# A change to a kernel

A Trainium2 kernel in raw Bass. Each change is traced through the code before it is run; then its result is given, and at the end why.

## The inputs

The reference program's inputs, by name, type and shape:

~~~text
L0_attn_x: float32 [4, 512, 512]
L0_attn_in_proj_w: float32 [2048, 512]
L0_attn_conv_w: float32 [1024, 4]
L0_attn_conv_b: float32 [1024]
L0_attn_x_proj_w: float32 [1296, 1024]
L0_attn_dt_proj_w: float32 [16, 16]
L0_attn_dt_proj_b: float32 [16]
L0_attn_A_log: float32 [16]
L0_attn_D: float32 [16]
L0_attn_out_proj_w: float32 [512, 1024]
L0_ffn_Wr: float32 [16, 512]
L0_ffn_br: float32 [16]
L0_ffn_W1: float32 [2048, 512]
L0_ffn_W2: float32 [512, 2048]
L1_attn_w_qkv: float32 [1536, 512]
L1_attn_w_proj: float32 [512, 512]
L1_attn_b_proj: float32 [512]
L1_ffn_Wg: float32 [8, 512, 512]
L1_ffn_Wu: float32 [8, 512, 512]
L1_ffn_Wd: float32 [8, 512, 512]
L1_ffn_Ga: float32 [2, 512, 64]
L1_ffn_Gb: float32 [2, 64, 512]
L1_ffn_Ua: float32 [2, 512, 64]
L1_ffn_Ub: float32 [2, 64, 512]
L1_ffn_Da: float32 [2, 512, 64]
L1_ffn_Db: float32 [2, 64, 512]
L1_ffn_Wr: float32 [512, 8]
L1_ffn_temperature: float32 [1]
~~~

## The kernel

This version passes the check below. Parts that the changes do not touch are left out, as marked.

~~~python
import math
from contextlib import ExitStack
import concourse.bass as bass
from concourse import mybir
F32 = mybir.dt.float32
F32R = mybir.dt.float32r
ALU = mybir.AluOpType
ACT = mybir.ActivationFunctionType
AX_X = mybir.AxisListType.X
P = 128
NB, SEQ, DM = 4, 512, 512
TOK = NB * SEQ
NCH = TOK // P
CPB = SEQ // P
KT = DM // P
DI = 2 * DM
IT = DI // P
NH, HD = 16, 64
NS = 128
TAPS = 4
EPS = 1e-5
XC = DI + NH + 2 * NS
class Kit:
    def __init__(self, nc, ctx, tag):
        self.nc, self.ctx, self.tag, self.sems = nc, ctx, tag, []
        ctx.callback(self.close)
    def sb(self, name, shape, dt=F32):
        return self.ctx.enter_context(self.nc.sbuf_tensor(f"{self.tag}_{name}", shape, dt))
    def ps(self, name, shape):
        return self.ctx.enter_context(self.nc.psum_tensor(f"{self.tag}_{name}", shape, F32))
    def sem(self, name):
        self.sems.append(self.nc.alloc_semaphore(f"{self.tag}_{name}"))
        return self.sems[-1]
    def close(self):
        self.nc.clear_and_free_semaphores(self.sems)
        self.nc.all_engine_barrier()
    def block(self):
        return self.ctx.enter_context(self.nc.Block())
class Chain:
    def __init__(self, eng, sem, per):
        self.eng, self.sem, self.per, self.base, self.k = eng, sem, per, 0, 0
# ... lines 42 to 52 left out
def raw(ap):
    return ap.bitcast(F32)
def product(pe, out, lhs, rhs, first=True, last=True):
# ... lines 56 to 65 left out
def inverse_deviation(nc, pool, mv, rstd, const, s_mv, s_eps, s_rstd, n):
    pool.wait_ge(s_mv, n)
    nc.gpsimd.tensor_tensor(rstd, mv[:, 1:2], const[:, 0:1], ALU.add).then_inc(s_eps, 1)
    pool.wait_ge(s_eps, n)
    nc.gpsimd.tensor_tensor(rstd, rstd, const[:, 1:2], ALU.pow).then_inc(s_rstd, 1)
# ... lines 71 to 75 left out
class Map:
    def __init__(self, nc, tag, pos):
        self.nc, self.tag, self.pos = nc, tag, pos
    def sb(self, name, shape, dt=F32):
        size = 4 * math.prod(shape[1:])
        line = 128 if size >= 2048 else 32
# ... lines 82 to 88 stand in the diff
        GRP = 4
        TPG = MT // GRP
        BC = NH + 2 * NS
# ... lines 92 to 108 stand in the diff
        at_wh = lay.pos
        w_hi = lay.sb("w_hi", [P, GRP, KT, TPG * P], F32R)
# ... lines 111 to 113 left out
        conv = lay.sb("conv", [P, 2, SEQ])
        out_hi, out_lo = (lay.sb(n, [P, 2, SEQ], F32R) for n in ("out_hi", "out_lo"))
        out_z = lay.sb("out_z", [P, 2, SEQ])
        at_end = lay.pos
        cw = lay.sb("cw", [P, IT, TAPS])
        cb = lay.sb("cb", [P, IT])
        assert max(lay.pos, at_end + 4 * DM) <= nc.sbuf_top, (lay.pos, at_end + 4 * DM, nc.sbuf_top)
# ... lines 121 to 127 stand in the diff
        places += [(at_wh + 4 * KB * i, at_wl + 4 * KB * i) for i in range(3)]
        wx_hi = [nc.alloc_sbuf_tensor_at(f"mix_wx_hi{i}", [P, DI], F32R, offset=a) for i, (a, _) in enumerate(places)]
        wx_lo = [nc.alloc_sbuf_tensor_at(f"mix_wx_lo{i}", [P, DI], F32R, offset=b) for i, (_, b) in enumerate(places)]
        wx_raw = {i: nc.alloc_sbuf_tensor_at(f"mix_wx_raw{i}", [P, DI], F32, offset=places[i][1]) for i in IN_PLACE}
        lay.pos = at_raw
        wb_hi, wb_lo = (lay.sb(n, [P, IT, BC], F32R) for n in ("wb_hi", "wb_lo"))
        lay.pos = at_wh + 16 * KB
# ... lines 135 to 137 left out
        lay.pos = at_xh + 20 * KB
# ... lines 139 to 141 left out
        lay.pos = at_xl + 20 * KB
# ... lines 143 to 152 left out
        stats, mv = lay.sb("stats", [P, 6]), lay.sb("mv", [P, 2])
        rstd, const = lay.sb("rstd", [P, 1]), lay.sb("const", [P, 2])
        assert lay.pos <= at_xl + 24 * KB
        lay.pos = at_wh + 12 * KB
# ... lines 157 to 160 left out
        lay.pos = at_wl + 12 * KB
        z_raw = lay.sb("z_raw", [P, IT, P])
        lay.pos = at_xh + 24 * KB
        x1 = lay.sb("x1", [P, 2, IT, P], F32R)
        lay.pos = at_xl + 24 * KB
        xf, state = lay.sb("xf", [P, NH, HD]), lay.sb("state", [P, NH, HD])
        lay.pos = at_out
        st_hi, st_lo = lay.sb("st_hi", [P, NH, HD], F32R), lay.sb("st_lo", [P, NH, HD], F32R)
        g_hi = lay.sb("g_hi", [P, IT, P], F32R)
        g_lo, g_f = (nc.alloc_sbuf_tensor_at(f"mix_{n}", [P, IT, P], dt, offset=at_out + 12 * KB)
                     for n, dt in (("g_lo", F32R), ("g_f", F32)))
        lay.pos = at_end
        rr = lay.sb("rr", [P, DM])
        xin = (x0, x1)
        dtw = wdt[0:NH, DI:DI + NH]
# ... lines 176 to 185 stand in the diff
        wo_part = lambda w, i: w[:, 2 * i:2 * i + 2].rearrange("p k n -> p (k n)")
        tp = k.ps("tp", [P, 4, 512])
        acc = k.ps("acc", [P, 4, 512])
        pa, pb, pc, psm = (tp[:, i] for i in range(4))
        pd = acc
        BCT, CT, CB = psm[:, 0:2 * NS], psm[:, 0:P], psm[:, 2 * NS:2 * NS + P]
        SUM, WDT = psm[:, 384:384 + 3 * NH], psm[:, 384:384 + IT * NH]
        x_of = lambda v, b, kt: v[:, bass.ds(b * (KT * SEQ) + kt * SEQ, SEQ)]
        LASTB = NB - 1
        s_x = [k.sem(f"x_loaded{b}") for b in range(NB)]
        s_w = [k.sem(f"w_loaded{g}") for g in range(2)]
        s_small = k.sem("conv_params_loaded")
        s_ident = k.sem("ident_ready")
        s_xT = k.sem("x_transposed")
        s_xhi, s_xlo = k.sem("x_hi_ready"), k.sem("x_lo_ready")
        s_whi, s_wlo = k.sem("w_hi_ready"), k.sem("w_lo_ready")
# ... lines 202 to 206 left out
        s_sh, s_sl, s_sz = ([k.sem(f"{n}_stored{i}") for i in range(2)] for n in ("x_hi", "x_lo", "z"))
        s_early = k.sem("next_phase_loaded")
        s_x0 = [k.sem(f"x_chunk_loaded{c}") for c in range(CPB)]
# ... lines 210 to 213 left out
        s_bwhi, s_bwlo = k.sem("BC_weights_hi"), k.sem("BC_weights_lo")
        s_xwhi, s_xwlo = k.sem("X_weights_hi"), k.sem("X_weights_lo")
# ... lines 216 to 218 left out
        s_lz, s_lr = k.sem("z_loaded"), k.sem("residual_loaded")
        s_p0, s_p1, s_p2 = k.sem("X_left_half_summed"), k.sem("X_right_half_summed"), k.sem("BC_summed")
        s_xc, s_bc = k.sem("X_half_copied"), k.sem("BC_copied")
        s_t2, s_bct, s_cb = k.sem("BC_transposed"), k.sem("BC_turned_copied"), k.sem("CB_summed")
        s_na, s_u, s_a = k.sem("minus_abs_dt_ready"), k.sem("exp_dt_ready"), k.sem("a_ready")
        s_sum, s_ed, s_ek = k.sem("a_sums_ready"), k.sem("decays_ready"), k.sem("state_decay_ready")
# ... lines 225 to 227 left out
        s_cbm, s_mix = k.sem("CB_masked"), k.sem("mix_ready")
        s_xs, s_xd, s_xdec = k.sem("X_dt_ready"), k.sem("X_D_ready"), k.sem("X_decayed_ready")
        s_yoff, s_ydiag, s_st = k.sem("y_from_state_summed"), k.sem("y_in_chunk_summed"), k.sem("state_summed")
        s_y1, s_yx, s_y = k.sem("y_decayed"), k.sem("skip_added"), k.sem("y_ready")
# ... lines 232 to 237 left out
        s_op, s_rr, s_mv, s_eps, s_rstd = (k.sem(n) for n in ("out_proj_summed", "residual_added", "mv_ready",
                                                             "eps_added", "rstd_ready"))
# ... lines 240 to 247 stand in the diff
                step(2 * i + 1, 0, i + 1, False, 2)
                step(2 * i + 2, 1, i + 1, False, 2)
# ... lines 250 to 253 left out
        def _(sp):
# ... lines 255 to 260 left out
            def load_x(b):
                sp.dma_start(x_tok[:, b], t["x"][b].rearrange("(c p) d -> p c d", p=P)).then_inc(s_x[b], 16)
# ... lines 263 to 283 left out
            def batch(b, last=False):
                for j in range(IT):
# ... lines 286 to 294 left out
                    if last and j == 5:
                        sp.wait_ge(s_zacc, LASTB * IT + TPG)
                        sp.dma_start(stage(7), t["x_wx"][:, 7]).then_inc(s_wl[1], 16)
# ... lines 298 to 302 left out
            sp.dma_start(wdt[0:NH, 0:DI], t["x_wdt"]).then_inc(s_early, 16)
            sp.dma_start(wdt[0:NH, DI:DI + NH], t["dtw"]).then_inc(s_early, 16)
# ... lines 305 to 311 stand in the diff
                sp.wait_ge(s_sh[i], 16 * (IT // 2 + 1))
                sp.wait_ge(s_sl[i], 16 * (IT // 2 + 1))
            sp.dma_start(raw(x0[:, 0]), t["xh"][:, :, 0:P].rearrange("j p n -> p j n")).then_inc(s_early, 16)
            sp.dma_start(raw(x0[:, 1]), t["xl"][:, :, 0:P].rearrange("j p n -> p j n")).then_inc(s_early, 16)
            with sp.Fori(1, LASTB) as b:
# ... lines 317 to 326 left out
            def step(g, slot, turn, first, left):
                if left == 2:
                    sp.wait_ge(s_p0, g + 1)
                    sp.wait_ge(s_p1, g + 1)
# ... lines 331 to 361 stand in the diff
                    pool.wait_ge(s_st, c)
                nc.gpsimd.tensor_tensor(xdec[:], xs[:], ed[:, 1].unsqueeze(2).broadcast_to([P, NH, HD]),
                                        ALU.mult).then_inc(s_xdec, 1)
            def parts(c):
                pool.wait_ge(s_bhi, c + 1)
                nc.gpsimd.tensor_tensor(b_lo[:], bcd[:, NH:NH + NS], raw(b_hi[:]), ALU.subtract).then_inc(s_blo, 1)
                pool.wait_ge(s_cthi, c + 1)
                nc.gpsimd.tensor_tensor(ct_lo[:], bct[:, NS:2 * NS], raw(ct_hi[:]), ALU.subtract).then_inc(s_ctlo, 1)
            pool.wait_ge(s_zacc, LASTB * IT)
# ... lines 371 to 391 left out
            def step(g, slot, turn, first, left):
# ... lines 393 to 401 left out
                if first:
                    for i in range(WO):
                        pool.wait_ge(s_owhi, i + 1)
                        nc.gpsimd.tensor_tensor(wo_part(wo_lo, i), wo_part(wo_raw, i), raw(wo_part(wo_hi, i)),
                                                ALU.subtract).then_inc(s_owlo, 1)
                if not first:
# ... lines 408 to 416 stand in the diff
                act.wait_ge(s_p2, c + 1)
                if not isinstance(c, int) or c:
                    act.wait_ge(s_blo, c)
                nc.scalar.activation(bcd[:, 0:BC], pc[:, 0:BC], ACT.Copy).then_inc(s_bc, 1)
            def b_high(c, first=False):
# ... lines 422 to 424 left out
                nc.scalar.activation(b_hi[:], bcd[:, NH:NH + NS], ACT.Copy).then_inc(s_bhi, 1)
            def c_high(c):
                act.wait_ge(s_bct, c + 1)
                nc.scalar.activation(ct_hi[:], bct[:, NS:2 * NS], ACT.Copy).then_inc(s_cthi, 1)
# ... lines 429 to 434 stand in the diff
            def dt_exp(c):
                act.wait_ge(s_na, c + 1)
                nc.scalar.activation(u[:], na[:], ACT.Exp).then_inc(s_u, 1)
            def turned_copy(c):
                act.wait_ge(s_t2, c + 1)
                if not isinstance(c, int) or c:
                    act.wait_ge(s_ctlo, c)
                nc.scalar.activation(bct[:], BCT, ACT.Copy).then_inc(s_bct, 1)
# ... lines 443 to 449 left out
            def sums(c):
                act.wait_ge(s_sum, c + 1)
                nc.scalar.activation(c_hi[:], CT, ACT.Copy).then_inc(s_ch, 1)
                act.wait_ge(s_y1, c)
                act.wait_ge(s_xdec, c)
                act.wait_ge(s_ek, c)
                nc.scalar.activation(ed[:].rearrange("p k h -> p (k h)"), SUM, ACT.Exp).then_inc(s_ed, 1)
                act.wait_ge(s_c2, c + 1)
                nc.scalar.activation(d_lhs[:], raw(c_two[:]), ACT.Identity, bias=PLUS, scale=MINUS).then_inc(s_dl, 1)
# ... lines 459 to 465 stand in the diff
                                     ACT.Relu, scale=-1.0).then_inc(s_rel, 1)
            def decay_exp(c):
                act.wait_ge(s_rel, c + 1)
                nc.scalar.activation(decay[:], decay[:], ACT.Exp, scale=-1.0).then_inc(s_dec, 1)
            def x_weights(i):
                if i in IN_PLACE:
                    act.wait_ge(s_wl[i - STAGED], 16)
# ... lines 473 to 479 stand in the diff
                    act.wait_ge(s_zacc, LASTB * IT)
                    x_weights(0)
                if j == 2:
                    act.wait_ge(s_wdt, 1)
                    nc.scalar.activation(wb_hi[:, :, 0:NH], WDT.rearrange("p (k n) -> p k n", k=IT),
                                         ACT.Copy).then_inc(s_bwhi, 1)
# ... lines 486 to 501 left out
                if j == 7:
                    act.wait_ge(s_sum, 1)
                    nc.scalar.activation(c_hi[:], CT, ACT.Copy).then_inc(s_ch, 1)
                    x_weights(6)
            def step(g, slot, turn, first, left):
                if left:
# ... lines 508 to 510 left out
                    turned_copy(g + 1)
# ... lines 512 to 521 stand in the diff
                    clamp(g + 1)
# ... lines 523 to 526 left out
            def hi_of_x(b):
                for kt in range(KT):
                    n = b * KT + kt
                    act.wait_ge(s_xT, n + 1)
# ... lines 531 to 581 left out
        def _(pe):
# ... lines 583 to 624 left out
            def step(g, slot, turn, first, left):
# ... lines 626 to 642 left out
                if left:
                    pe.wait_ge(s_blo, g + 1)
                    pe.wait_ge(s_xdlo, g + 1)
                    pe.wait_ge(s_y1, g + 1)
                    for i in range(2):
                        ins = product(pe, pd[:, i], (b_hi[:], b_lo[:]), (half_of(xdec_hi, i), half_of(xdec_lo, i)))
                    ins.then_inc(s_st, 1)
                    pe.wait_ge(s_xc, 2 * g + 2)
                    if not first:
                        pe.wait_ge(s_rr, g)
                    for kt in range(3):
# ... lines 654 to 659 stand in the diff
                                       y[:, 2 * j:2 * j + 2].rearrange("p h d -> p (h d)"), ident[:])
                ins.then_inc(s_yT, 1)
                if left:
# ... lines 663 to 667 left out
                    for kt in range(3, IT - 1):
# ... lines 669 to 674 stand in the diff
                elif not first:
                    pe.wait_ge(s_rr, g)
                if first:
                    pe.wait_ge(s_owlo, WO)
                for kt in range(IT):
# ... lines 680 to 689 stand in the diff
                    ins.then_inc(s_wdt, 1)
                if m == 7:
                    pe.wait_ge(s_bwlo, 2)
# ... lines 693 to 702 left out
            def turn_x(b):
                pe.wait_ge(s_x[b], 16)
                for kt in range(KT):
                    n = b * KT + kt
                    if n >= 4:
                        pe.wait_ge(s_xlo, n - 3)
                    for c in range(CPB):
                        ins = pe.transpose(tp[:, n % 4, bass.ts(c, P)], x_tok[:, b, c, bass.ts(kt, P)], ident[:])
                    ins.then_inc(s_xT, 1)
# ... lines 712 to 752 left out
        def _(dve):
# ... lines 754 to 852 left out
            def residual_sum(g):
                dve.wait_ge(s_op, g + 1)
                dve.wait_ge(s_lr, 16 * (g + 1))
                tt(rr[:], pa[:], rr[:], ALU.add).then_inc(s_rr, 1)
# ... lines 857 to 865 stand in the diff
                if left:
                    dt_in(g + 1)
                dve.wait_ge(s_yoff, g + 1)
                tt(y[:], pd[:, 0:2].rearrange("p q (h d) -> p (q h) d", d=HD), heads(ed[:, 0], HD),
                   ALU.mult).then_inc(s_y1, 1)
                if not first:
                    statistics(g - 1)
                dve.wait_ge(s_y1, g + 1)
                dve.wait_ge(s_xd, g + 1)
                tt(flat(y[:]), flat(y[:]), flat(xd[:]), ALU.add).then_inc(s_yx, 1)
                dve.wait_ge(s_yx, g + 1)
                dve.wait_ge(s_ydiag, g + 1)
                tt(flat(y[:]), flat(y[:]), pd[:, 2:4].rearrange("p q n -> p (q n)"), ALU.add).then_inc(s_y, 1)
                if left:
                    dve.wait_ge(s_st, g + 1)
                    dve.wait_ge(s_sd, g + 1)
                    for i in range(2):
# ... lines 883 to 890 stand in the diff
                dve.wait_ge(s_yT, g + 1)
# ... lines 892 to 894 left out
                tt(g_f[:].rearrange("p k n -> p (k n)"), pd[:, 2:4].rearrange("p q n -> p (q n)"),
                   z_raw[:].rearrange("p k n -> p (k n)"), ALU.mult).then_inc(s_g, 1)
                if left:
                    dve.wait_ge(s_sthi, g + 2)
                    tt(st_lo[:], state[:], raw(st_hi[:]), ALU.subtract).then_inc(s_stlo, 1)
# ... lines 900 to 945 left out
            with dve.Fori(1, LASTB) as b:
                batch(b, False)
            batch(LASTB, False, True)
            for i in range(4, IT):
                x_weights(i)
            mixed(0)
# ... lines 952 to 963 stand in the diff
    nc.gpsimd.tensor_tensor(rstd, rstd, minus_half, ALU.pow).then_inc(s_rstd, 1)
# ... lines 965 to 969 left out
class Part:
# ... lines 971 to 983 stand in the diff
    h_f = m_.sb("h_f", [P, 2, SEQ])
    cmp1, cmp2 = (m_.sb(n, [P, CPB, NE, NE]) for n in ("cmp1", "cmp2"))
    wts = m_.sb("wts", [P, NCH, NE])
    rw_raw = m_.sb("rw_raw", [P, KT, NE])
    rw = m_.sb("rw", [P, KT, 2 * NE], F32R)
    rb = m_.sb("rb", [P, NE])
    lower = m_.sb("lower", [P, NE, NE])
    lg, pr, sel = (m_.sb(n, [P, CPB, NE]) for n in ("lg", "pr", "sel"))
    sum1 = m_.sb("sum1", [P, CPB])
    minus_half = m_.sb("minus_half", [P, CPB])
# ... lines 994 to 1001 stand in the diff
    s_xT, s_xhi, s_xlo = sem("x_transposed"), sem("x_hi_ready"), sem("x_lo_ready")
    s_rwhi, s_rwlo = sem("router_hi_ready"), sem("router_lo_ready")
# ... lines 1004 to 1012 left out
    s_bn, s_mv, s_eps, s_rstd = (sem(n) for n in ("bn_stats_ready", "mv_ready", "eps_added", "rstd_ready"))
# ... lines 1014 to 1016 left out
    def units(eng, unit):
        unit(0, True, False)
        unit(1, False, False)
        with eng.Fori(2, UNITS - 1) as u:
# ... lines 1021 to 1037 stand in the diff
            sp.wait_ge(s_small, 32)
            sp.wait_ge(s_ulo, F * u + F)
            sp.dma_start(up_raw[:], t["f_up"][bass.ds(u + 1, 1), :, 0].rearrange(
                "o p f k c -> (o p) f k c")).then_inc(s_lu, 16)
            sp.wait_ge(s_small, 32)
# ... lines 1043 to 1045 left out
        sp.dma_start(w_qkv[:], t["qkv_w"]).then_inc(s_wq, 16)
# ... lines 1047 to 1049 left out
    def gpsimd(pool, ahead):
        nc.gpsimd.memset(minus_half[:], -0.5).then_inc(s_mem, 1)
        nc.gpsimd.memset(lower[:], 1.0).then_inc(s_mem, 1)
# ... lines 1053 to 1058 stand in the diff
                    m = F * NB * u + F * tt + f
                    pool.wait_ge(s_hhi, m + 1)
                    nc.gpsimd.tensor_tensor(h_lo[:, f], h_f[:, f % 2], raw(h_hi[:, f]), ALU.subtract).then_inc(s_hlo, 1)
                    if last and tt:
                        pool.wait_ge(s_whi, F * (tt - 1) + f + 1)
                        nc.gpsimd.tensor_tensor(wq_lo[tt - 1][:, f], w_qkv[:, f, bass.ts(tt - 1, DM)],
                                                raw(wq_hi[tt - 1][:, f]), ALU.subtract).then_inc(s_wlo, 1)
                    if last and tt >= 2 and f == 1:
                        deviations(tt - 1)
        def deviations(n):
            pool.wait_ge(s_mv, CPB * n)
# ... lines 1070 to 1074 left out
    def scalar(act):
        def turned_logits(b):
# ... lines 1077 to 1096 stand in the diff
                    m = F * NB * u + F * tt + f
                    act.wait_ge(s_up, m + 1)
                    if not (first and m < 2):
                        act.wait_ge(s_hlo, m - 1)
                    nc.scalar.activation(h_f[:, f % 2], pu[f], ACT.Gelu).then_inc(s_hf, 1)
                    if tt == NB - 1 and not last:
# ... lines 1103 to 1110 left out
                    if last and tt:
                        act.wait_ge(s_wq, 16)
                        act.wait_ge(s_up, F * NB * u + F * tt)
                        nc.scalar.activation(wq_hi[tt - 1][:, f], w_qkv[:, f, bass.ts(tt - 1, DM)],
                                             ACT.Copy).then_inc(s_whi, 1)
# ... lines 1116 to 1118 left out
        units(act, unit)
# ... lines 1120 to 1144 stand in the diff
            ins = pe.transpose(pd[0][:, bass.ts(g, 2 * NE)], logT[:, g // CPB, bass.ts(g % CPB, P)],
                               ident[0:2 * NE, 0:2 * NE])
# ... lines 1147 to 1175 left out
    def vector(dve, ahead):
        chain = Chain(dve, c_dve, 0)
        link = chain.link
# ... lines 1179 to 1196 stand in the diff
        tt_(wts[:], wts[:], parts[:, :, NE:2 * NE], ALU.add).then_inc(s_lgc, 1)
        dve.wait_ge(s_lgc, 1)
# ... lines 1199 to 1265 left out
        dve.wait_ge(s_small, 32)
        dve.wait_ge(s_mem, 3)
# ... lines 1268 to 1272 left out
        for part in range(F):
            finish(NB - 2, part)
# ... lines 1275 to 1281 stand in the diff
        G = DM // P
# ... lines 1283 to 1285 left out
        NE, R = 8, 64
        SLOTS = 2 * NE
        PC = 2 * CPB
# ... lines 1289 to 1294 left out
        FIRST = ((0, 0), (0, 1), (1, 0), (2, 0))
# ... lines 1296 to 1303 stand in the diff
        qT = at_a.sb("qT", [P, CPB, G, P])
        wq_lo = [at_a.sb(f"wq_lo{i}", [P, KT, DM], F32R) for i in range(3)]
# ... lines 1306 to 1308 left out
        ax_hi, ax_lo = (at_a.sb(n, [P, KT, P], F32R) for n in ("x_hi", "x_lo"))
# ... lines 1310 to 1312 left out
        astats, amv = at_a.sb("stats", [P, 6]), at_a.sb("mv", [P, 2])
        arstd, shift, const = at_a.sb("rstd", [P, 1]), at_a.sb("shift", [P, 1]), at_a.sb("const", [P, 3])
# ... lines 1315 to 1320 left out
        at_a.pos = pos + 80 * KB
# ... lines 1322 to 1325 left out
        rr = at_a.sb("rr", [P, DM])
# ... lines 1327 to 1333 left out
        for first, parts in ((at_m.pos, (0,)), (pos + 64 * KB, (1,)), (pos, (2, 3, 4)), (pos + 32 * KB, (5, 6))):
# ... lines 1335 to 1339 left out
        at_m.pos = pos + 24 * KB
        dn_hi = at_m.sb("dn_hi", [P, 2, 2, DM], F32R)
        at_m.pos = pos + 72 * KB
        dn_raw = at_m.sb("dn_raw", [P, 2, DM])
        cmp_2 = at_m.sb("cmp2", [P, PC, NE, NE])
        stats, mv, rstd = at_m.sb("stats", [P, PC, 6]), at_m.sb("mv", [P, PC, 2]), at_m.sb("rstd", [P, PC])
        at_m.pos = pos + 80 * KB
# ... lines 1347 to 1354 left out
        up_raw = at_m.sb("up_raw", [P, 2, 2, 2, KT, P])
# ... lines 1356 to 1358 left out
        rw_raw = at_m.sb("rw_raw", [P, KT, NE])
        rw = at_m.sb("rw", [P, KT, 2 * NE], F32R)
        rb = at_m.sb("rb", [P, 1])
        sum1, sum2 = at_m.sb("sum1", [P, PC]), at_m.sb("sum2", [P, PC])
        minus_half = at_m.sb("minus_half", [P, CPB])
# ... lines 1364 to 1373 left out
        pt, pq, pk, pv = (k.ps(n, [P, 512]) for n in ("pt", "pq", "pk", "pv"))
# ... lines 1375 to 1379 left out
        s_whi, s_wlo = k.sem("qkv_hi_ready"), k.sem("qkv_lo_ready")
# ... lines 1381 to 1383 left out
        s_xT, s_xhi, s_xlo = (k.sem(n) for n in ("x_transposed", "x_hi_ready", "x_lo_ready"))
# ... lines 1385 to 1396 left out
        s_small = k.sem("router_loaded")
        s_lu = [k.sem(f"up_loaded{i}") for i in range(2)]
# ... lines 1399 to 1401 left out
        s_mem = k.sem("constants_ready")
# ... lines 1403 to 1406 left out
        s_rwhi, s_rwlo = k.sem("router_hi_ready"), k.sem("router_lo_ready")
# ... lines 1408 to 1418 left out
        s_ring, s_free = k.sem("ring_summed"), k.sem("ring_taken")
# ... lines 1420 to 1426 stand in the diff
        def reach(eng, sem, count):
            if not isinstance(count, int) or count > 0:
# ... lines 1429 to 1633 left out
        def _(act):
# ... lines 1635 to 1690 left out
            def up_high(n, par, turn, q):
                src = (block_a(par, 0, 0), block_a(par, 0, 1), block_a(par, 0, 0), s3[:], block_a(par, 1, 0),
                       block_a(par, 1, 1), block_a(par, 0, 1))[q]
                if q == 0:
                    act.wait_ge(s_lu[par], 16 * turn + 16)
                    if at(n, 0):
                        act.wait_ge(s_wlo, 3 * KT)
                    if at(n, *LORA):
                        act.wait_ge(s_free, merged(n))
                if q in (2, 3, 4, 6):
                    act.wait_ge(s_sum, 4 * n + {3: 1, 4: 2, 2: 3, 6: 4}[q])
                reach(act, s_up, 14 * (n - 1) + 2 * q + 2)
                copy(a_hi[q][:], src).then_inc(s_ahi, 1)
# ... lines 1704 to 1846 left out
        def _(pe):
            pe.sem_inc(s_oT, 1)
            pe.sem_inc(s_p, 1)
            def turn_x(n):
                if n:
                    pe.wait_ge(s_xlo, n)
                pe.wait_ge(f_end["s_norm"], n + 1)
                for kt in range(KT):
                    ins = pe.transpose(pt[:, bass.ts(kt, P)], acc[:, n, bass.ts(kt, P)], ident[:])
                ins.then_inc(s_xT, 1)
# ... lines 1857 to 1964 left out
            def logits(bank, b):
                for kt in range(KT):
                    ins = pe.matmul(bank[0:NE], rw_raw[:, kt], xr[:, kt, bass.ts(b, SEQ)], start=kt == 0, stop=kt == KT - 1)
                return ins
# ... lines 1969 to 2083 left out
        def _(dve):
# ... lines 2085 to 2165 left out
            def up_low(n, par, q):
                src = (block_a(par, 0, 0), block_a(par, 0, 1), block_a(par, 0, 0), s3[:], block_a(par, 1, 0),
                       block_a(par, 1, 1), block_a(par, 0, 1))[q]
                dve.wait_ge(s_ahi, 7 * n + q + 1)
                tt_(a_lo[q][:], src, raw(a_hi[q][:]), ALU.subtract).then_inc(s_alo, 1)
# ... lines 2171 to 2430 left out
            for part in range(2, 7):
# ... lines 2432 to 2442 stand in the diff
        return w.T.reshape(w.shape[1] // P, P, w.shape[0]).transpose(1, 0, 2)
# ... lines 2444 to 2469 left out
        "f_up": up_tiles(a["L0_ffn_W1"].T.reshape(DM, 4, 1, DM).transpose(1, 2, 0, 3)),
# ... lines 2471 to 2498 left out
~~~

## The check

Each version is built for the chip and then run in the instruction-level simulator with its race detector on. The run must end, and the outputs must be finite and agree with the reference within bounds. A version can fail by a data race, a semaphore race, a deadlock, NaN or inf, wrong values, a read of memory that it has not written, or a refusal by the build. The simulator fills memory that was never written with NaN and refuses most reads of bytes that still belong to an earlier tile.

## Change 1, to the kernel above

~~~diff
--- before.py
+++ after.py
@@ -82,7 +82,7 @@
         offset = (self.pos + line - 1) // line * line
         self.pos = offset + size
         return self.nc.alloc_sbuf_tensor_at(f"{self.tag}_{name}", shape, dt, offset=offset)
-def mixer(nc, t, ident):
+def mixer(nc, t, ident, res, xc_hi, xc_lo, up_raw, s_x3, s_up0):
     with ExitStack() as ctx:
         k = Kit(nc, ctx, "mix")
         MT = 2 * IT
@@ -92,17 +92,18 @@
         half = NH // 2
         KB = 1024
         ROWS = NB * IT
-        pre = nc.alloc_sbuf_tensor_at("pre", [P, TOK * DM // P], F32, offset=nc.sbuf_base)
-        lay = Map(nc, "mix", nc.sbuf_base + 4 * TOK * DM // P)
+        lay = Map(nc, "mix", nc.sbuf_base)
+        at_xh = lay.pos
+        x_hi = lay.sb("x_hi", [P, NB * KT * SEQ], F32R)
+        at_pre = lay.pos
+        pre = lay.sb("pre", [P, TOK * DM // P])
+        at_xl = lay.pos
+        x_lo = lay.sb("x_lo", [P, NB * KT * SEQ], F32R)
         x0 = lay.sb("x0", [P, 2, IT, P], F32R)
         at_dt = lay.pos
         wdt = lay.sb("wdt", [P, DI + NH])
         per_head = lay.sb("heads", [P, 3, NH])
         assert lay.pos % 128 == 0
-        at_xh = lay.pos
-        x_hi = lay.sb("x_hi", [P, NB * KT * SEQ], F32R)
-        at_xl = lay.pos
-        x_lo = lay.sb("x_lo", [P, NB * KT * SEQ], F32R)
         at_raw = lay.pos
         w_raw = lay.sb("w_raw", [P, 2, KT, TPG * P])
         lay.pos = at_raw + 8 * IT * BC
@@ -121,7 +122,7 @@
         x_tok = pre[:].rearrange("p (b c d) -> p b c d", b=NB, c=CPB)
         lay.pos = at_dt
         xdec_hi = lay.sb("xdec_hi", [P, NH, HD], F32R)
-        xdec, xdec_lo = (nc.alloc_sbuf_tensor_at(f"mix_{n}", [P, NH, HD], dt, offset=nc.sbuf_base + 28 * KB)
+        xdec, xdec_lo = (nc.alloc_sbuf_tensor_at(f"mix_{n}", [P, NH, HD], dt, offset=at_pre + 28 * KB)
                          for n, dt in (("xdec", F32), ("xdec_lo", F32R)))
         IN_PLACE = (6, 7)
         places = [(at_xh + 4 * KB * i, at_xl + 4 * KB * i) for i in range(5)]
@@ -176,10 +177,10 @@
         dtb, a_pos, d_skip = (per_head[:, i] for i in range(3))
         SIGN, ODD, MINUS, PLUS = (row_mask[:, i:i + 1] for i in range(4))
         HP = NH * P
-        decay, mix = (pre[:, i * HP:(i + 1) * HP].rearrange("p (h l) -> p h l", h=NH) for i in range(2))
-        xs, xd, y = (pre[:, 2 * HP + i * DI:2 * HP + (i + 1) * DI].rearrange("p (h d) -> p h d", h=NH)
-                     for i in range(3))
-        stage = lambda i: wx_raw[i][:] if i in IN_PLACE else pre[:, i * DI:(i + 1) * DI]
+        mix, decay = (pre[:, i:i + HP].rearrange("p (h l) -> p h l", h=NH) for i in (0, HP + 3 * DI))
+        xs, xd, y = (pre[:, HP + i * DI:HP + (i + 1) * DI].rearrange("p (h d) -> p h d", h=NH) for i in range(3))
+        SLOT = (5, 0, 1, 2, 3, 4)
+        stage = lambda i: wx_raw[i][:] if i in IN_PLACE else pre[:, SLOT[i] * DI:(SLOT[i] + 1) * DI]
         STAGED = IT - len(IN_PLACE)
         stage_bc = pre[:, STAGED * DI:STAGED * DI + IT * 2 * NS].rearrange("p (k n) -> p k n", k=IT)
         WO = IT // 2
@@ -240,8 +241,11 @@
         s_bn = k.sem("bn_stats_ready")
         s_x1, s_out = k.sem("x1_ready"), k.sem("x1_stored")
         s_state = k.sem("state_zeroed")
+        s_res = [k.sem(f"results_loaded{b}") for b in range(NB - 1)]
+        s_rT, s_rhi, s_rlo = k.sem("results_turned"), k.sem("results_hi_ready"), k.sem("results_lo_ready")
         c_dve, c_set = k.sem("dve_steps"), k.sem("dve_setup_steps")
         block = k.block()
+        SPARE = (pb, pc, psm, pd[:, 0], pd[:, 1])
         def chunks(eng, step):
             step(0, 1, 0, True, 2)
             with eng.Fori(0, (NCH - 4) // 2) as i:
@@ -305,7 +309,9 @@
             for n, name in enumerate(("dtb", "a_log", "d_skip")):
                 sp.dma_start(per_head[:, n], t[name]).then_inc(s_early, 16)
             sp.wait_ge(s_xT, NB * KT)
-            sp.dma_start(pre[:, 0:STAGED * DI], t["x_wx"][:, 0:STAGED].rearrange("p k n -> p (k n)")).then_inc(s_early, 16)
+            sp.dma_start(stage(0), t["x_wx"][:, 0]).then_inc(s_early, 16)
+            sp.dma_start(pre[:, 0:(STAGED - 1) * DI],
+                         t["x_wx"][:, 1:STAGED].rearrange("p k n -> p (k n)")).then_inc(s_early, 16)
             sp.dma_start(pre[:, STAGED * DI:STAGED * DI + IT * 2 * NS],
                          t["x_wbc"].rearrange("p k n -> p (k n)")).then_inc(s_early, 16)
             for i in range(2):
@@ -331,31 +337,46 @@
                     x_load(g + 2, 1 - slot)
                 if not first:
                     sp.wait_ge(s_x1, g)
-                    sp.dma_start(t["x1"][bass.ds(g * P - P, P), :], rr[:]).then_inc(s_out, 16)
-                    sp.wait_ge(s_out, 16 * g)
+                    if left:
+                        sp.dma_start(t["x1"][bass.ds(g * P - P, P), :], rr[:]).then_inc(s_out, 16)
+                        sp.wait_ge(s_out, 16 * g)
                 sp.dma_start(rr[:], t["x_rows"][bass.ds(g * P, P), :]).then_inc(s_lr, 16)
                 if left:
                     sp.wait_ge(s_g, g + 1)
                     z_load(g + 1)
+                if left == 1:
+                    sp.wait_ge(s_p0, NCH)
+                    sp.wait_ge(s_p1, NCH)
+                    results(0, CPB, s_res[0])
+                    results(CPB, 2 * CPB, s_res[1])
+                    sp.wait_ge(s_yoff, NCH)
+                    sp.wait_ge(s_mix, NCH)
+                    results(2 * CPB, 3 * CPB, s_res[2])
+                    results(3 * CPB, NCH - 2, s_x3)
+                    sp.dma_start(up_raw[:], t["f_up"][0, :, 0]).then_inc(s_up0, 16)
+            def results(a, b, sem):
+                sp.dma_start(res[:, a:b], t["x1"][a * P:b * P, :].rearrange("(c p) d -> p c d", p=P)).then_inc(sem, 16)
             chunks(sp, step)
-            sp.wait_ge(s_x1, NCH)
-            sp.dma_start(t["x1"][TOK - P:TOK, :], rr[:]).then_inc(s_out, 16)
-            sp.wait_ge(s_out, 16 * NCH)
+            for b in range(NB - 1):
+                sp.wait_ge(s_res[b], 16)
+            sp.wait_ge(s_lr, 16 * NCH)
         @block.gpsimd
         def _(pool):
             nc.gpsimd.memset(ident[:], 0.0).then_inc(s_ident, 1)
             pool.wait_ge(s_ident, 1)
             nc.gpsimd.affine_select(out=ident[:], in_=ident[:], compare_op=ALU.not_equal, fill=1.0, base=0,
                                     pattern=[[-1, P]], channel_multiplier=1).then_inc(s_ident, 1)
-            def skip_and_decay(c, first=False):
+            def skip_and_decay(c, first=False, last=False):
                 pool.wait_ge(s_xc, 2 * c + 2)
                 if first:
-                    pool.wait_ge(s_xwlo, STAGED)
+                    pool.wait_ge(s_xwlo, 5)
                     pool.wait_ge(s_bwlo, 1)
                 else:
                     pool.wait_ge(s_yx, c)
                 nc.gpsimd.tensor_tensor(xd[:], xf[:], d_skip.unsqueeze(2).broadcast_to([P, NH, HD]),
                                         ALU.mult).then_inc(s_xd, 1)
+                if last:
+                    return
                 pool.wait_ge(s_xs, c + 1)
                 pool.wait_ge(s_ed, c + 1)
                 if not first:
@@ -408,9 +429,8 @@
                     inverse_deviation(nc, pool, mv[:], rstd[:], const[:], s_mv, s_eps, s_rstd, g)
                 if left:
                     parts(g + 1)
-                    skip_and_decay(g + 1)
+                    skip_and_decay(g + 1, last=left == 1)
             chunks(pool, step)
-            inverse_deviation(nc, pool, mv[:], rstd[:], const[:], s_mv, s_eps, s_rstd, NCH)
         @block.scalar
         def _(act):
             def bc_copy(c):
@@ -429,6 +449,9 @@
             def decayed_high(c):
                 act.wait_ge(s_xdec, c + 1)
                 nc.scalar.activation(xdec_hi[:], xdec[:], ACT.Copy).then_inc(s_xdhi, 1)
+            def result_high(i):
+                act.wait_ge(s_rT, i + 1)
+                nc.scalar.activation(xc_hi[:, i // KT, i % KT], SPARE[i % 5], ACT.Copy).then_inc(s_rhi, 1)
             def state_high(c):
                 act.wait_ge(s_sa, 2 * c + 2)
                 nc.scalar.activation(st_hi[:], state[:], ACT.Copy).then_inc(s_sthi, 1)
@@ -459,7 +482,8 @@
             def clamp(c, first=False):
                 act.wait_ge(s_diff, c + 1)
                 if first:
-                    act.wait_ge(s_xwlo, 2)
+                    act.wait_ge(s_xwlo, 1)
+                    act.wait_ge(s_bwlo, 1)
                 else:
                     act.wait_ge(s_mix, c)
                 nc.scalar.activation(decay[:].rearrange("p h l -> p (h l)"), pd[:].rearrange("p q n -> p (q n)"),
@@ -473,7 +497,7 @@
                 nc.scalar.activation(wx_hi[i][:], stage(i), ACT.Copy).then_inc(s_xwhi, 1)
             def ahead(j):
                 if j == 0:
-                    act.wait_ge(s_early, 144)
+                    act.wait_ge(s_early, 160)
                     act.wait_ge(s_wlo, GRP)
                     nc.scalar.activation(wb_hi[:, :, NH:BC], stage_bc, ACT.Copy).then_inc(s_bwhi, 1)
                 if j == 1:
@@ -512,10 +536,16 @@
                     c_high(g + 1)
                     state_high(g)
                     b_high(g + 1)
+                if not left:
+                    for i in range(KT):
+                        result_high(i)
                 act.wait_ge(s_g, g + 1)
                 if not first:
                     act.wait_ge(s_op, g)
                 nc.scalar.activation(g_hi[:], g_f[:], ACT.Copy).then_inc(s_ghi, 1)
+                if not left:
+                    for i in range(KT, 3 * KT):
+                        result_high(i)
                 if left:
                     x_copy(g + 1, 0)
                     sums(g + 1)
@@ -654,6 +684,9 @@
                         x_part(g + 1, slot, 0, kt)
                     cb_product(g + 1)
                     x_part(g + 1, slot, 0, 3)
+                else:
+                    for i in range(KT):
+                        turn_result(i)
                 pe.wait_ge(s_y, g + 1)
                 for j in range(IT):
                     ins = pe.transpose(pd[:, 2 + j // 4, bass.ts(j % 4, P)],
@@ -669,6 +702,9 @@
                         x_part(g + 1, slot, 1, kt)
                     exponents(g + 1)
                     x_part(g + 1, slot, 1, IT - 1)
+                else:
+                    for i in range(KT, 2 * KT):
+                        turn_result(i)
                 pe.wait_ge(s_glo, g + 1)
                 if left:
                     pe.wait_ge(s_xc, 2 * g + 3)
@@ -680,10 +716,26 @@
                     ins = product(pe, pa[:], (g_hi[:, kt], g_lo[:, kt]), (wo_hi[:, kt], wo_lo[:, kt]),
                                   kt == 0, kt == IT - 1)
                 ins.then_inc(s_op, 1)
+                if not left:
+                    for i in range(2 * KT, 3 * KT):
+                        turn_result(i)
+            def turn_result(i):
+                b, kt = i // KT, i % KT
+                if kt == 0:
+                    pe.wait_ge(s_res[b], 16)
+                if i == 0:
+                    pe.wait_ge(s_xc, 2 * NCH)
+                    pe.wait_ge(s_ed, NCH)
+                    pe.wait_ge(s_y1, NCH)
+                if i >= 5:
+                    pe.wait_ge(s_rlo, i - 4)
+                for c in range(CPB):
+                    ins = pe.transpose(SPARE[i % 5][:, bass.ts(c, P)], res[:, b * CPB + c, bass.ts(kt, P)], ident[:])
+                ins.then_inc(s_rT, 1)
             half_of = lambda v, i: v[:, i * half:(i + 1) * half].rearrange("p h d -> p (h d)")
             def ahead(m):
                 if m == 0:
-                    pe.wait_ge(s_early, 144)
+                    pe.wait_ge(s_early, 160)
                     for kt in range(IT):
                         ins = pe.matmul(WDT[:, kt * NH:(kt + 1) * NH], wdt[0:NH, bass.ts(kt, P)], dtw,
                                         start=True, stop=True)
@@ -857,9 +909,13 @@
             def statistics(g):
                 dve.wait_ge(s_rr, g + 1)
                 layer_norm_stats(nc, dve, rr[:], stats[:], mv[:], s_bn, s_mv, g + 1, s_tri)
-            def normalize(g):
+            def result_low(i):
+                dve.wait_ge(s_rhi, i + 1)
+                b, kt = i // KT, i % KT
+                tt(xc_lo[:, b, kt], SPARE[i % 5], raw(xc_hi[:, b, kt]), ALU.subtract).then_inc(s_rlo, 1)
+            def normalize(g, out=rr[:]):
                 dve.wait_ge(s_rstd, g + 1)
-                ts(rr[:], rr[:], mv[:, 0:1], rstd[:], ALU.subtract, ALU.mult).then_inc(s_x1, 1)
+                ts(out, rr[:], mv[:, 0:1], rstd[:], ALU.subtract, ALU.mult).then_inc(s_x1, 1)
             def step(g, slot, turn, first, left):
                 if not first:
                     residual_sum(g - 1)
@@ -883,8 +939,13 @@
                         part = flat(state[:, i * half:(i + 1) * half])
                         stt(out=part, in0=pd[:, i], scalar=keep[:, bass.ds(g, 1)], in1=part,
                             op0=ALU.mult, op1=ALU.add).then_inc(s_sa, 1)
-                if not first:
+                if left and not first:
                     normalize(g - 1)
+                if not left:
+                    dve.wait_ge(s_p1, NCH)
+                    normalize(g - 1, res[:, g - 1])
+                    result_low(0)
+                    result_low(1)
                 if left:
                     dt_chain(g + 1)
                     masked_cb(g + 1)
@@ -952,12 +1013,18 @@
             state_factor(0)
             scaled_x(0)
             chunks(dve, step)
+            result_low(2)
+            result_low(3)
             dve.wait_ge(s_ghi, NCH)
             tt(g_lo[:], g_f[:], raw(g_hi[:]), ALU.subtract).then_inc(s_glo, 1)
+            for i in range(KT, 3 * KT - 1):
+                result_low(i)
             residual_sum(NCH - 1)
-            statistics(NCH - 1)
-            normalize(NCH - 1)
-            dve.wait_ge(s_x1, NCH)
+            result_low(3 * KT - 1)
+            dve.wait_ge(s_rlo, 3 * KT)
+            dve.wait_ge(s_rr, NCH)
+            dve.wait_ge(s_x1, NCH - 1)
+        return at_end
 def inverse_deviations(nc, pool, mv, rstd, minus_half, s_eps, s_rstd, n):
     nc.gpsimd.tensor_scalar(rstd, mv[:, :, 1], EPS, None, ALU.add).then_inc(s_eps, 1)
     pool.wait_ge(s_eps, n)
@@ -971,13 +1038,13 @@
     def __init__(self, sync, gpsimd, scalar, tensor, vector, **ends):
         self.sync, self.gpsimd, self.scalar, self.tensor, self.vector = sync, gpsimd, scalar, tensor, vector
         self.ends = ends
-def ffn_part(nc, t, ident, acc, k, pos, pu, pd, w_qkv, wq_hi, wq_lo, s_whi, s_wlo):
+def ffn_part(nc, t, ident, acc, k, pos, xc_hi, xc_lo, up_raw, rr, s_x3, s_up0, pu, pd, w_qkv, wq_hi, wq_lo, s_whi, s_wlo):
     UNITS, NE, F = 4, 16, 4
+    LASTB = NB - 1
     LAST_M = F * NB * UNITS
-    m_ = Map(nc, "ffn", pos)
-    xc_hi, xc_lo = (m_.sb(n, [P, NB, KT, SEQ], F32R) for n in ("xc_hi", "xc_lo"))
+    m_ = Map(nc, "ffn", pos + 4 * 2 * NB * KT * SEQ)
     dn_raw = m_.sb("dn_raw", [P, F, DM])
-    up_raw = m_.sb("up_raw", [P, F, KT, P])
+    m_.pos += 4 * F * KT * P
     up_hi, up_lo = (m_.sb(n, [P, F, KT, P], F32R) for n in ("up_hi", "up_lo"))
     dn_hi, dn_lo = (m_.sb(n, [P, F, DM], F32R) for n in ("dn_hi", "dn_lo"))
     h_hi, h_lo = (m_.sb(n, [P, F, SEQ], F32R) for n in ("h_hi", "h_lo"))
@@ -994,8 +1061,8 @@
     stats, mv, rstd = m_.sb("stats", [P, CPB, 6]), m_.sb("mv", [P, CPB, 2]), m_.sb("rstd", [P, CPB])
     logT = dn_raw[0:2 * NE]
     sem = lambda name: k.sem(f"ffn_{name}")
-    s_x = [sem(f"x_loaded{b}") for b in range(NB)]
-    s_x0 = [sem(f"x_chunk_loaded{c}") for c in range(CPB)]
+    s_bn0, s_mv0, s_eps0, s_rstd0 = (sem(f"last_chunk_{n}") for n in ("bn_stats_ready", "mv_ready", "eps_added", "rstd_ready"))
+    s_x15 = sem("last_chunk_normalized")
     s_small = sem("small_loaded")
     s_lu, s_ld = sem("up_loaded"), sem("down_loaded")
     s_mem = sem("constants_ready")
@@ -1021,17 +1088,10 @@
             unit(u, False, False)
         unit(UNITS - 1, False, True)
     def sync(sp):
-        for c in range(CPB):
-            sp.dma_start(acc[:, c], t["x1"][c * P:(c + 1) * P, :]).then_inc(s_x0[c], 16)
         sp.dma_start(rw_raw[:], t["f_router"]).then_inc(s_small, 16)
         sp.dma_start(rb[:], t["f_rb"]).then_inc(s_small, 16)
-        def load_x(b):
-            sp.dma_start(acc[:, b * CPB:(b + 1) * CPB],
-                         t["x1"][b * SEQ:(b + 1) * SEQ, :].rearrange("(c p) d -> p c d", p=P)).then_inc(s_x[b], 16)
-        load_x(1)
-        load_x(2)
-        sp.dma_start(up_raw[:], t["f_up"][0, :, 0]).then_inc(s_lu, 16)
-        load_x(3)
+        sp.wait_ge(s_up0, 16)
+        sp.wait_ge(s_x3, 16)
         sp.wait_ge(s_wts, 1)
         sp.dma_start(dn_raw[:], t["f_dn"][0]).then_inc(s_ld, 16)
         def unit(u):
@@ -1053,6 +1113,11 @@
         pool.wait_ge(s_mem, 2)
         nc.gpsimd.affine_select(out=lower[:], in_=lower[:], compare_op=ALU.is_ge, fill=0.0, base=-1,
                                 pattern=[[1, NE], [-1, NE]], channel_multiplier=0).then_inc(s_mem, 1)
+        pool.wait_ge(s_mem, 1)
+        pool.wait_ge(s_mv0, 1)
+        nc.gpsimd.tensor_scalar(rstd[:, 0:1], mv[:, 0, 1:2], EPS, None, ALU.add).then_inc(s_eps0, 1)
+        pool.wait_ge(s_eps0, 1)
+        nc.gpsimd.tensor_tensor(rstd[:, 0:1], rstd[:, 0:1], minus_half[:, 0:1], ALU.pow).then_inc(s_rstd0, 1)
         def unit(u, first, last):
             for tt in range(NB):
                 for f in range(F):
@@ -1077,20 +1142,22 @@
             act.wait_ge(s_lg, b + 1)
             nc.scalar.activation(logT[:, b], pu[b][0:2 * NE], ACT.Copy).then_inc(s_lgT, 1)
         def up_high(u, f):
-            act.wait_ge(s_lu, 16 * u + 16)
+            if not isinstance(u, int) or u:
+                act.wait_ge(s_lu, 16 * u)
+            else:
+                act.wait_ge(s_up0, 16)
             nc.scalar.activation(up_hi[:, f], up_raw[:, f], ACT.Copy).then_inc(s_uhi, 1)
-        for b in range(NB):
-            for kt in range(KT):
-                act.wait_ge(s_xT, b * KT + kt + 1)
-                nc.scalar.activation(xc_hi[:, b, kt], pd[kt], ACT.Copy).then_inc(s_xhi, 1)
-            if b == 0:
-                act.wait_ge(s_small, 32)
-                nc.scalar.activation(rw[:, :, 0:NE], rw_raw[:], ACT.Copy).then_inc(s_rwhi, 1)
-            else:
-                turned_logits(b - 1)
-        turned_logits(NB - 1)
-        for f in range(F):
+        up_high(0, 0)
+        act.wait_ge(s_small, 32)
+        nc.scalar.activation(rw[:, :, 0:NE], rw_raw[:], ACT.Copy).then_inc(s_rwhi, 1)
+        for f in range(1, F):
             up_high(0, f)
+        for b in range(LASTB):
+            turned_logits(b)
+        for kt in range(KT):
+            act.wait_ge(s_xT, kt + 1)
+            nc.scalar.activation(xc_hi[:, LASTB, kt], pd[kt], ACT.Copy).then_inc(s_xhi, 1)
+        turned_logits(LASTB)
         def unit(u, first, last):
             for tt in range(NB):
                 for f in range(F):
@@ -1120,25 +1187,24 @@
     def tensor(pe, ahead):
         def logits(b):
             pe.wait_ge(s_rwlo, 1)
-            pe.wait_ge(s_xlo, b * KT + KT)
+            if b == LASTB:
+                pe.wait_ge(s_xlo, KT)
             for kt in range(KT):
                 pe.matmul(pu[b][0:2 * NE], rw[:, kt], xc_hi[:, b, kt], start=kt == 0, stop=False)
                 ins = pe.matmul(pu[b][0:NE], rw[:, kt, 0:NE], xc_lo[:, b, kt], start=False, stop=kt == KT - 1)
             ins.then_inc(s_lg, 1)
-        for c in range(CPB):
-            pe.wait_ge(s_x0[c], 16)
+        def turn_x(c):
             for kt in range(KT):
-                ins = pe.transpose(pd[kt][:, bass.ts(c, P)], acc[:, c, bass.ts(kt, P)], ident[:])
+                ins = pe.transpose(pd[kt][:, bass.ts(c, P)], acc[:, LASTB * CPB + c, bass.ts(kt, P)], ident[:])
                 if c == CPB - 1:
                     ins.then_inc(s_xT, 1)
-        for b in range(1, NB):
-            pe.wait_ge(s_x[b], 16)
-            for kt in range(KT):
-                pe.wait_ge(s_xlo, b * KT + kt - KT + 1)
-                for c in range(CPB):
-                    ins = pe.transpose(pd[kt][:, bass.ts(c, P)], acc[:, b * CPB + c, bass.ts(kt, P)], ident[:])
-                ins.then_inc(s_xT, 1)
-            logits(b - 1)
+        pe.wait_ge(s_x3, 16)
+        for c in range(CPB - 1):
+            turn_x(c)
+        for b in range(LASTB):
+            logits(b)
+        pe.wait_ge(s_x15, 1)
+        turn_x(CPB - 1)
         logits(NB - 1)
         pe.wait_ge(s_lgT, NB)
         for g in range(NCH):
@@ -1179,18 +1245,22 @@
         tt_, stt, ts = nc.vector.tensor_tensor, nc.vector.scalar_tensor_tensor, nc.vector.tensor_scalar
         red = nc.vector.tensor_reduce
         over = lambda ap, n: ap.unsqueeze(2).broadcast_to([P, ap.shape[1], n])
-        for b in range(NB):
-            for kt in range(KT):
-                dve.wait_ge(s_xhi, b * KT + kt + 1)
-                tt_(xc_lo[:, b, kt], pd[kt], raw(xc_hi[:, b, kt]), ALU.subtract).then_inc(s_xlo, 1)
-            if b == 0:
-                dve.wait_ge(s_rwhi, 1)
-                tt_(rw[:, :, NE:2 * NE], rw_raw[:], raw(rw[:, :, 0:NE]), ALU.subtract).then_inc(s_rwlo, 1)
+        nc.vector.bn_stats(stats[:, 0], rr[:]).then_inc(s_bn0, 1)
+        dve.wait_ge(s_bn0, 1)
+        nc.vector.bn_aggr(mv[:, 0], stats[:, 0]).then_inc(s_mv0, 1)
         def up_low(u, f):
             dve.wait_ge(s_uhi, F * u + f + 1)
             tt_(up_lo[:, f], up_raw[:, f], raw(up_hi[:, f]), ALU.subtract).then_inc(s_ulo, 1)
-        for f in range(F):
+        up_low(0, 0)
+        dve.wait_ge(s_rwhi, 1)
+        tt_(rw[:, :, NE:2 * NE], rw_raw[:], raw(rw[:, :, 0:NE]), ALU.subtract).then_inc(s_rwlo, 1)
+        dve.wait_ge(s_rstd0, 1)
+        ts(acc[:, NCH - 1], rr[:], mv[:, 0, 0:1], rstd[:, 0:1], ALU.subtract, ALU.mult).then_inc(s_x15, 1)
+        for f in range(1, F):
             up_low(0, f)
+        for kt in range(KT):
+            dve.wait_ge(s_xhi, kt + 1)
+            tt_(xc_lo[:, LASTB, kt], pd[kt], raw(xc_hi[:, LASTB, kt]), ALU.subtract).then_inc(s_xlo, 1)
         dve.wait_ge(s_wts, 1)
         parts = pd[0][:, 0:NCH * 2 * NE].rearrange("p (c e) -> p c e", c=NCH)
         link(nc.vector.tensor_copy(wts[:], parts[:, :, 0:NE]))
@@ -1275,7 +1345,7 @@
         return lambda: [finish(NB - 1, part) for part in range(F)]
     return Part(sync, gpsimd, scalar, tensor, vector, s_hf=s_hf, s_acc=s_acc, s_norm=s_norm, s_dlo=s_dlo, s_ulo=s_ulo,
                 s_dn=s_dn, hidden=LAST_M, downs=CPB * LAST_M, weights=F * UNITS)
-def ffn_attn_experts(nc, t, ident, acc, w_qkv):
+def ffn_attn_experts(nc, t, ident, acc, w_qkv, pos, xc_hi, xc_lo, up_raw_f, rr_f, s_x3, s_up0):
     with ExitStack() as ctx:
         k = Kit(nc, ctx, "attn")
         AH, AD = 16, 32
@@ -1296,8 +1366,7 @@
         TAIL = NCH - CPB
         AHEAD = {8: (0, 1), 9: (2, 3), 10: (4, 5), 11: (6,), 12: (7,)}
         PARTS_AT, PLAIN_AT, TOKENS_AT = 11, 12, 13
-        w_pos = nc.sbuf_base - 4 * KT * 3 * DM
-        pos = nc.sbuf_base
+        w_pos = pos - 4 * KT * 3 * DM
         KB = 1024
         at_a = Map(nc, "attn", pos)
         wq_hi = [at_a.sb(f"wq_hi{i}", [P, KT, DM], F32R) for i in range(3)]
@@ -1420,7 +1489,7 @@
         s_bn, s_mv, s_eps, s_rstd = (k.sem(n) for n in ("bn_stats_ready", "mv_ready", "eps_added", "rstd_ready"))
         s_norm, s_out = k.sem("normalized"), k.sem("stored")
         c_router = k.sem("dve_router_steps")
-        ffn = ffn_part(nc, t, ident, acc, k, pos, [b[:] for b in (pt, pq, pk, pv)],
+        ffn = ffn_part(nc, t, ident, acc, k, pos, xc_hi, xc_lo, up_raw_f, rr_f, s_x3, s_up0, [b[:] for b in (pt, pq, pk, pv)],
                        [pvk[:, 0], pvk[:, 1], po[:, 0], po[:, 1]], w_qkv, wq_hi, wq_lo, s_whi, s_wlo)
         f_end = ffn.ends
         block = k.block()
@@ -2432,11 +2501,19 @@
                 finish(1, part)
             dve.wait_ge(s_norm, NCH)
 def build(nc, t):
-    with nc.sbuf_tensor("ident", [P, P], F32) as ident:
-        mixer(nc, t, ident)
-        with nc.sbuf_tensor("acc", [P, NCH, DM], F32) as acc:
-            with nc.sbuf_tensor("w_qkv", [P, KT, 3 * DM], F32) as w_qkv:
-                ffn_attn_experts(nc, t, ident, acc, w_qkv)
+    with ExitStack() as ctx, nc.sbuf_tensor("ident", [P, P], F32) as ident:
+        link = Kit(nc, ctx, "link")
+        s_x3, s_up0 = link.sem("results_loaded3"), link.sem("up_loaded")
+        lay = Map(nc, "all", nc.sbuf_base)
+        acc = lay.sb("acc", [P, NCH, DM])
+        w_qkv = lay.sb("w_qkv", [P, KT, 3 * DM])
+        pos = lay.pos
+        xc_hi, xc_lo = (lay.sb(n, [P, NB, KT, SEQ], F32R) for n in ("xc_hi", "xc_lo"))
+        lay.pos += 4 * 4 * DM
+        up_raw = lay.sb("up_raw", [P, 4, KT, P])
+        at_rr = mixer(nc, t, ident, acc, xc_hi, xc_lo, up_raw, s_x3, s_up0)
+        rr = nc.alloc_sbuf_tensor_at("all_rr", [P, DM], F32, offset=at_rr)
+        ffn_attn_experts(nc, t, ident, acc, w_qkv, pos, xc_hi, xc_lo, up_raw, rr, s_x3, s_up0)
 def lay_out(inp):
     import numpy as np
     def cm(w):
~~~

### Trace

1. Hunks in order.
   - The `mixer` signature gains `res`, `xc_hi`, `xc_lo`, `up_raw`, `s_x3` and `s_up0`.
   - The layout becomes `x_hi`, `pre`, `x_lo`, `x0`, `wdt`, and `xdec` is re-based on `at_pre`.
   - `mix` and `decay` move inside `pre`; `SLOT` permutes the staged weights.
   - New semaphores `s_res`, `s_rT`, `s_rhi`, `s_rlo`, and five `SPARE` banks.
   - The early load splits, so 144 becomes 160.
   - SP reloads finished chunks into `res`; the last x1 stores and the last deviation go.
   - ACT, PE and DVE gain `result_high`, `turn_result` and `result_low`, and `skip_and_decay` gains `last`.
   - The FFN part drops its x loads, normalizes chunk 15 itself, and turns only batch 3.
   - `build` places `acc`, `w_qkv`, `xc_hi`, `xc_lo` and `up_raw` with one `Map`.

2. Mixer map, in KiB from the base:
   - `x_hi` 0–32, `pre` 32–64, `x_lo` 64–96, `x0` 96–104.
   - `wdt` plus heads take 4160+192 = 4352 bytes, ending at 108.25, a multiple of 128 bytes.
   - `wb_hi` and `wb_lo` 108.25–125.25, `w_hi` from 125.25, `w_lo` from 157.25, then `conv`, `out_hi`, `out_lo` and `out_z`, giving `at_end` = 205.25.

   The pieces are only permuted, so the size assert sees the same sum. Outer map: `acc` 0–32, `w_qkv` 32–56, `xc_hi` 56–88, `xc_lo` 88–120, `up_raw` 128–136. `m_` starts at `pos`+64 KiB and skips 4*F*KT*P = 8 KiB after `dn_raw`, which is exactly `up_raw`. `w_pos = pos - 24 KiB` is still `w_qkv`.

3. Staging. `stage(0)` is slot 5 (20–24 of `pre`), stages 1–5 are slots 0–4, and BC is 24–32. `decay` covers 20–28, so `clamp(first)` needs stage 0 and BC: `s_xwlo, 1` and `s_bwlo, 1`. `xd` covers 12–16, slot 3, stage 4: `s_xwlo, 5`. `mix` covers 0–8, stages 1 and 2, and `mixed(0)` comes on DVE after the weights up to 7. `stage(7)` takes the `wx_raw` branch, so `SLOT[7]` is never evaluated. The early DMAs number 2+3+2+1+2 = 10, giving 160 in both printed waits. Other waits on `s_early`, if any, are left out.

4. What does SP overwrite in step 14? Chunk 13 is stored and `s_out` reaches 16*14, so DRAM chunks 0–13 are complete before any `results`. The loads of 0–16 KiB land on `wx_hi[0..3]`, after `s_p0` and `s_p1` reach 16. Slot 1 (`x1`, 24–32) carries chunk 15, and its products end at the same counts. The load of 16–24 KiB also covers the tensors at `at_xh + 20 * KB`, whose names are left out; it additionally waits for `s_yoff` and `s_mix` at 16. `up_raw` 128–136 falls in `wx_hi[5..7]` (125.25–137.25), also finished. The PSUM page has matmuls completing in program order, so `s_p1` covers earlier products.

5. Can SP block the others while it waits for `s_yoff` 16 and `s_mix` 16? `z_load(15)` and the chunk-14 residual load are already issued. Behind these waits remain the last two `results` loads, the `up_raw` load and the chunk-15 `rr` load, none of which either count needs. In step 15 SP waits `s_x1` 15, which `normalize(14, res[:, 14])` supplies, so `rr` has been read before its reload.

6. PSUM in step 15. Transposes 0–3 go to `pb`, `pc`, `psm`, `pd[:,0]`, and 4 to `pd[:,1]`. `s_xc` 32 frees `pb`. `bc_copy(15)` read `pc`, as an ACT instruction whose result feeds everything after it. `s_ed` 16 frees SUM; CT was read earlier on ACT, and by DVE for `c_two` before `s_y1` 16. The CB quarter of `psm` is read for the masked product that leads to mix 15, which the in-chunk product must have used before this point; its printed wait is left out. `s_y1` 16 frees `pd[:,0:2]`. yT and g use `pd[:,2:4]`, the projection uses `pa`: separate banks.

7. Ring by hand:
   - PE turns 0–3, does yT, turns 4, then 5 (rlo 1), 6 (rlo 2), 7 (rlo 3).
   - DVE does low 0 and 1 before waiting yT, then g, then low 2 and 3, then waits `s_ghi`.
   - ACT does high 0–3, waits `s_g`, writes `g_hi`, then high 4–11.
   - Turn 7 needs low 2, after g, which needs yT, already issued. PE then waits `s_glo`, does the projection, and turns 8 (rlo 4, low 3 issued before `g_lo`) through 11 (rlo 7).
   - DVE lows 4–10 follow the turns; `residual_sum(15)` needs `s_op` 16, which PE signals before turn 8.

   No cycle forms. The bank reuse `i >= 5` waits for low i-5, the exact last reader.

8. Overwritten SBUF. `xc_hi` batch 0 (56–64) lies on the upper half of `decay` and on `xdec`; both are consumed before turn 0 or by state product 14. Batches 1 and 2 (64–80) lie on `wx_lo[0..3]`. `xc_lo` batch 0 (88–96) lies on `xf` and `state`. `xf` was last read by `xd(15)`, which DVE waited for through `s_xd`, and by scaling on DVE itself; `state` was last read by `st_hi` and `st_lo` in step 14. Batch 1 lies on `x0`. Batch 2 (104–112) lies on `xdec_hi`, the heads and part of `wb_hi`, all past their last use.

9. Does dropping `xdec(15)` starve a wait? `sums(15)` wants 15, which chunks 0–14 give. PE wants `s_xdlo` g+1 only under `left`, at most 15. The place of `decayed_high` in ACT's step is left out; a call with c = 15 would hang, but nothing printed consumes that value.

10. Mixer end. SP waits for `s_res` and `s_lr` 256. DVE waits for `s_rlo` 12, `s_rr` 16, `s_x1` 15. `s_x3` and `s_up0` belong to `link`, so the mixer's clear leaves them alone. They are waited by PE, SP and ACT in the next part. Chunk 15's `rr` stays at 205.25 KiB; the printed FFN tensors end near 200 KiB.

11. FFN start. DVE makes `mv[:,0]`. Pool waits `s_mem` 2, then `s_mv0`, adds EPS, waits `s_eps0`, raises to -0.5. DVE waits `s_rstd0` and writes `acc[:, 15]`. PE turns chunks 12–14 after `s_x3`, runs logits 0–2, waits `s_x15`, turns the last, and waits `s_xlo` 4 for logits 3. ACT does its up and router halves and copies three logits before `s_xT`. DVE needs `s_uhi` 1, `s_rwhi`, then `s_uhi` 2–4, in ACT's order. The transposes of `logT` into `pd[0]` come after `s_xlo` 4. Load u+1 raises `s_lu` to 16(u+1), which `up_high` expects. Later waits on `s_xlo` or `s_xhi`, if any, are left out.

12. Weighing: no printed line gives a fault. The riskiest new access is the `res` reload over live weights and the 20–24 KiB tensors; the waits on `s_p0`, `s_p1`, `s_yoff` and `s_mix` at NCH close it, as far as printed readers go. The remaining doubt is in hidden readers and counts. A pass is expected.

Verdict before the run: it passes the check (chance of passing: 77 in 100).

### Result

The version read memory that it had not written, or went out of bounds.

~~~text
RuntimeError: Attempt to read data for sbuf tensor all_rr_4365 (id: 96) accessed memory that's potentially conflicting with
  - mix_rr_137 (line 84, 
~~~

## Trying a fix

The message refuses a read through `all_rr_4365` (id 96), because the bytes conflict with `mix_rr_137`, made at line 84, the allocation in `Map.sb`; it is cut after that. The change makes `mixer` return `at_end` and lets `build` allocate a second tensor, `all_rr`, at that offset. Chunk 15's sum is written only through the mixer's `rr`, by `residual_sum(NCH - 1)`. Nothing writes `all_rr`, and `bn_stats(stats[:, 0], rr[:])` in the next part reads it first, so the bytes still belong to `mix_rr`. The repair carries the written tensor itself across the call. Returning it covers both readers, `bn_stats` and the normalization; a copy would itself need a legal source. `acc`, `xc_hi`, `xc_lo` and `up_raw` already cross as one tensor each.

~~~diff
--- before.py
+++ after.py
@@ -1025,5 +1025,5 @@
             dve.wait_ge(s_rr, NCH)
             dve.wait_ge(s_x1, NCH - 1)
-        return at_end
+        return rr
 def inverse_deviations(nc, pool, mv, rstd, minus_half, s_eps, s_rstd, n):
     nc.gpsimd.tensor_scalar(rstd, mv[:, :, 1], EPS, None, ALU.add).then_inc(s_eps, 1)
@@ -2512,6 +2512,5 @@
         lay.pos += 4 * 4 * DM
         up_raw = lay.sb("up_raw", [P, 4, KT, P])
-        at_rr = mixer(nc, t, ident, acc, xc_hi, xc_lo, up_raw, s_x3, s_up0)
-        rr = nc.alloc_sbuf_tensor_at("all_rr", [P, DM], F32, offset=at_rr)
+        rr = mixer(nc, t, ident, acc, xc_hi, xc_lo, up_raw, s_x3, s_up0)
         ffn_attn_experts(nc, t, ident, acc, w_qkv, pos, xc_hi, xc_lo, up_raw, rr, s_x3, s_up0)
 def lay_out(inp):
~~~

Writer and readers of chunk 15's row now name one tensor at the same address, so the refusal has no second owner to report. No count, wait or space total moves, and the printed FFN tensors end below 205.25 KiB. The mixer had run to its end, so the risk lies after this read: the last-chunk chain, the hidden waits of the FFN part, or a left-out early write over these bytes. A pass is likely. Chance of passing: 86 in 100.

The patched version passed the check.

The run confirms that reading the last sum through `mix_rr`'s own tensor satisfies the check, and that no later fault of a kind the check finds was hidden; the patched version was not run on a chip. The instructions, addresses and waits are those of the failing version, so the patch only quiets the ownership check. It gives up no overlap and no part of the change, and the printed code shows no other place to mend.

## Why change 1 failed

The deciding rule comes from the stated check, which "refuses most reads of bytes that still belong to an earlier tile". Ownership goes by the tensor that wrote the bytes, so an equal offset does not pass it on. Before the change no sum crossed the phases in SBUF: the mixer stored `rr` to `t["x1"]` itself, and the FFN part's DMAs wrote `acc` before anything read it.

On a chip both names would be the same 2 KiB per partition. The mixer ends after `dve.wait_ge(s_rr, NCH)`, and `Kit.close` issues `all_engine_barrier()`, so the printed code gives the read the right bytes (not run).

The trace in hindsight. Step 10 stopped short. It said "Chunk 15's `rr` stays at 205.25 KiB; the printed FFN tensors end near 200 KiB", which checks that the bytes survive but not under which tensor they are read. Step 2 walked the outer map without listing `all_rr`, and step 11 began with "DVE makes `mv[:,0]`" without asking through which tensor that instruction's source had been written. The two lines `return at_end` and `alloc_sbuf_tensor_at("all_rr", ...)`, set beside `rr = lay.sb("rr", [P, DM])` and the check's sentence on earlier tiles, would have shown it. The other carried buffers, `acc`, `xc_hi`, `xc_lo` and `up_raw`, are passed into the mixer as handles, and `rr` alone was rebuilt from an offset.

Step 12 then concluded that "no printed line gives a fault" and named the `res` reload as the riskiest new access, but the deciding lines are printed in the diff, and the refused access is the read of `rr`. The patched version keeps the `res` reload as it was and passes.

To carry over. When a change carries data from one phase to the next in raw Bass, check that the first read goes through the tensor that was last written, or a view of it; most reads through a second `alloc_sbuf_tensor_at` over the same offset are refused by this simulator when it is read before being written, even if the bytes are right.
